# A change to a kernel

A Trainium2 kernel in Tile for eight cores. Each change is traced through the code before it is run; then its result is given, and at the end why.

## The inputs

From the reference program:

~~~python
kernel_name = 'mk_xattn_ffn_d2_seqx_r4_5e1875'
~~~

The reference program's inputs, by name, type and shape, before any split over the cores:

~~~text
x: bfloat16 [4, 512, 256]
ctx_1024: bfloat16 [4, 512, 256]
L0_xattn_Wq: bfloat16 [256, 16]
L0_xattn_bq: bfloat16 [16]
L0_xattn_Wk: bfloat16 [256, 16]
L0_xattn_bk: bfloat16 [16]
L0_xattn_Wv: bfloat16 [256, 16]
L0_xattn_bv: bfloat16 [16]
L0_xattn_Wc: bfloat16 [256, 256]
L0_xattn_bc: bfloat16 [256]
L0_xattn_Wo: bfloat16 [256, 256]
L0_xattn_bo: bfloat16 [256]
L0_ffn_gate_w: bfloat16 [8, 256]
L0_ffn_w_up: bfloat16 [8, 512, 256]
L0_ffn_w_down: bfloat16 [8, 256, 512]
L0_ffn_expert_bias: bfloat16 [8]
L1_xattn_Wq: bfloat16 [256, 256]
L1_xattn_bq: bfloat16 [256]
L1_xattn_Wk: bfloat16 [256, 256]
L1_xattn_bk: bfloat16 [256]
L1_xattn_Wv: bfloat16 [256, 256]
L1_xattn_bv: bfloat16 [256]
L1_xattn_Wo: bfloat16 [256, 256]
L1_xattn_bo: bfloat16 [256]
L1_ffn_Wg: bfloat16 [256, 12]
L1_ffn_Wup: bfloat16 [12, 256, 1024]
L1_ffn_bup: bfloat16 [12, 1024]
L1_ffn_Wdown: bfloat16 [12, 1024, 256]
L1_ffn_bdown: bfloat16 [12, 256]
~~~

## The kernel

This version passes the check below.

~~~python
from contextlib import ExitStack
from concourse import bass, mybir
from concourse.masks import make_identity
from concourse.replica_groups import CoreAddress, get_dma_mask_from_physical, logical_to_physical_core_id
BF = mybir.dt.bfloat16
F16 = mybir.dt.float16
F32 = mybir.dt.float32
U32 = mybir.dt.uint32
I32 = mybir.dt.int32
ALU = mybir.AluOpType
ACT = mybir.ActivationFunctionType
AX = mybir.AxisListType
ET = mybir.EngineType
def input_shard_spec():
    b = ("core_a", "core_b")
    return {"x": (b, None, None), "ctx_1024": (b, None, None)}
def kernel(tc, ins, outs):
    nc = tc.nc
    ins = {k: v[tuple(slice(None) for _ in v.shape)] for k, v in ins.items()}
    out = outs[0][:, :, :]
    with ExitStack() as st:
        cp = st.enter_context(tc.sbuf_pool(name="const", bufs=1))
        wp = st.enter_context(tc.sbuf_pool(name="work", bufs=2))
        dp = st.enter_context(tc.tile_pool(name="scratch", bufs=1, space=bass.MemoryType.DRAM))
        psx = ExitStack()
        ps = psx.enter_context(tc.psum_pool(name="psA", bufs=2))
        turn = [0]
        def bank(tag, dt=F32):
            return ps.tile([128, 512 if dt == F32 else 1024], dt, tag=tag, name=tag, bufs=2)
        def sps(dt=F32):
            turn[0] += 1
            return bank("s" if turn[0] % 2 else "c", dt)
        def op(dt=F32):
            return bank("o", dt)
        def sm(dt=F32):
            return bank("m", dt)
        half = nc.sync.partition_id() % 2
        ctx = cp.tile([128, 4, 256], BF, name="ctx", tag="ctx")
        nc.scalar.dma_start(out=ctx[:], in_=ins["ctx_1024"][0].rearrange("(b p) d -> p b d", p=128))
        xb = cp.tile([128, 2, 256], BF, name="xb")
        xv = ins["x"][0].rearrange("(t i two) d -> two i t d", t=2, two=2)
        nc.sync.dma_start(out=xb[:], in_=xv[bass.ds(half, 1)].rearrange("o i t d -> (o i) t d"))
        w0 = cp.tile([128, 2, 48], BF, name="w0")
        for i, n in enumerate(("Wk", "Wq", "Wv")):
            (nc.scalar if i < 2 else nc.sync).dma_start(out=w0[:, :, 16 * i:16 * i + 16], in_=ins["L0_xattn_" + n].rearrange("(k p) n -> p k n", p=128))
        def mat(name, eng=nc.sync):
            t = cp.tile([128, 2, ins[name].shape[1]], BF, name="m_" + name, tag="m_" + name)
            eng.dma_start(out=t[:], in_=ins[name].rearrange("(k p) n -> p k n", p=128))
            return t
        Wc0 = mat("L0_xattn_Wc")
        Wo0 = mat("L0_xattn_Wo")
        ident = cp.tile([128, 128], BF, name="ident")
        make_identity(nc, ident[:])
        b0c = cp.tile([16, 3], BF, name="b0c")
        for i, n in enumerate(("bk", "bq", "bv")):
            nc.gpsimd.dma_start(out=b0c[:, i:i + 1], in_=ins["L0_xattn_" + n].unsqueeze(1))
        bcv = cp.tile([128, 4], BF, name="bcv")
        nc.gpsimd.dma_start(out=bcv[:, 0:2], in_=ins["L0_xattn_bc"].rearrange("(k p) -> p k", p=128), allow_slow_non_contiguous=True)
        wu0 = cp.tile([128, 2, 8, 512], BF, name="wu0", tag="wu0")
        wd0 = cp.tile([128, 4, 8, 256], BF, name="wd0", tag="wd0")
        for e in range(8):
            nc.sync.dma_start_transpose(out=wu0[:, :, e, :], in_=ins["L0_ffn_w_up"][e])
            nc.sync.dma_start_transpose(out=wd0[:, :, e, :], in_=ins["L0_ffn_w_down"][e])
            if e == 0:
                Wk1 = mat("L1_xattn_Wk")
            elif e == 1:
                Wv1 = mat("L1_xattn_Wv")
            elif e == 2:
                Wq1 = mat("L1_xattn_Wq")
            elif e == 3:
                Wo1 = mat("L1_xattn_Wo")
        Wg1 = mat("L1_ffn_Wg")
        zero = cp.tile([128, 512], BF, name="zero")
        nc.vector.memset(zero[:].bitcast(F32), 0.0)
        mhalf = cp.tile([128, 1], F32, name="mhalf")
        nc.vector.memset(mhalf[:], -0.5)
        ones = cp.tile([1, 1], BF, name="ones")
        nc.vector.memset(ones[:], 1.0)
        allone = cp.tile([128, 128], BF, name="allone")
        nc.vector.memset(allone[:], 1.0)
        bdp = cp.tile([128, 256], BF, name="bdp")
        nc.vector.memset(bdp[:], 0.0)
        bupp = cp.tile([128, 128], BF, name="bupp")
        nc.vector.memset(bupp[:], 0.0)
        nc.sync.dma_start(out=bdp[0:12, :], in_=ins["L1_ffn_bdown"][:, :])
        nc.sync.dma_start(out=bupp[0:96, :], in_=ins["L1_ffn_bup"].rearrange("e (m p) -> (e m) p", p=128))
        wu1, wd1 = [], []
        for e in range(12):
            t = cp.tile([128, 2, 1024], BF, name=f"wu1_{e}")
            nc.sync.dma_start(out=t[:], in_=ins["L1_ffn_Wup"][e].rearrange("(k p) n -> p k n", p=128))
            wu1.append(t)
            t = cp.tile([128, 8, 256], BF, name=f"wd1_{e}")
            nc.sync.dma_start(out=t[:], in_=ins["L1_ffn_Wdown"][e].rearrange("(k p) n -> p k n", p=128))
            wd1.append(t)
        wpad = []
        for nm_ in ("k", "q"):
            t = cp.tile([128, 2, 16, 32], BF, name="wpad_" + nm_, tag="wpad_" + nm_)
            bt = cp.tile([1, 16, 32], BF, name="bpad_" + nm_)
            nc.vector.memset(t[:].rearrange("p a b c -> p (a b c)").bitcast(F32), 0.0)
            nc.gpsimd.memset(bt[:].rearrange("p a b -> p (a b)").bitcast(F32), 0.0)
            if nm_ == "k":
                nc.gpsimd.memset(bt[:, :, 0:1], 1.0)
            wpad.append((t, bt))
        kbd = cp.tile([128, 16, 512], BF, name="kbd", tag="kbd")
        for g in range(2):
            nc.gpsimd.memset(kbd[:, 4 * g:4 * g + 4].rearrange("p a b -> p (a b)").bitcast(F32), 0.0)
        mv = cp.tile([128, 2, 2], F32, name="mv")
        ve = cp.tile([128, 2], F32, name="ve")
        rs = cp.tile([128, 2], F32, name="rs")
        stt = cp.tile([128, 2, 6], F32, name="stt")
        xn = cp.tile([128, 2, 256], BF, name="xn")
        xTs = [cp.tile([128, 2, 256], BF, name=f"xT{i}") for i in range(2)]
        def ln(x, t):
            nc.vector.bn_stats(stt[:, t, :], x[:, t, :])
            nc.vector.bn_aggr(mv[:, t, :], stt[:, t, :])
            last = nc.vector.tensor_scalar_add(ve[:, t:t + 1], mv[:, t, 1:2], 1e-5)
            nc.gpsimd.tensor_tensor(rs[:, t:t + 1], ve[:, t:t + 1], mhalf[:], op=ALU.pow)
            nc.vector.tensor_scalar(out=xn[:, t, :], in0=x[:, t, :], scalar1=mv[:, t, 0:1], scalar2=rs[:, t:t + 1], op0=ALU.subtract, op1=ALU.mult)
            return last
        def tr(a, dst, t):
            p = sm(BF)
            for k in range(2):
                nc.tensor.transpose(p[:, k * 128:k * 128 + 128], a[:, t, k * 128:(k + 1) * 128], ident[:])
            nc.vector.tensor_copy(dst[:, :, t * 128:(t + 1) * 128], p[:, 0:256].rearrange("p (k n) -> p k n", k=2))
        def keep(n, src):
            j = bank("s")
            for _ in range(n):
                nc.tensor.matmul(j[:, 0:src.shape[-1]], lhsT=zero[:, 0:128], rhs=src, start=True, stop=True)
        keep(6, zero[:])
        ctxT = cp.tile([128, 2, 512], BF, name="ctxT", tag="ctxT")
        for k in range(2):
            p = sm(BF)
            for b in range(4):
                nc.tensor.transpose(p[:, b * 128:(b + 1) * 128], ctx[:, b, k * 128:(k + 1) * 128], ident[:])
            nc.scalar.copy(ctxT[:, k, :], p[:, 0:512])
        for t in range(2):
            nc.vector.bn_stats(stt[:, t, :], xb[:, t, :])
            nc.vector.bn_aggr(mv[:, t, :], stt[:, t, :])
        nc.vector.tensor_scalar_add(ve[:], mv[:, :, 1], 1e-5)
        nc.gpsimd.tensor_tensor(rs[:], ve[:], mhalf[:].to_broadcast([128, 2]), op=ALU.pow)
        for t in range(2):
            nc.vector.tensor_scalar(out=xn[:, t, :], in0=xb[:, t, :], scalar1=mv[:, t, 0:1], scalar2=rs[:, t:t + 1], op0=ALU.subtract, op1=ALU.mult)
        b0f = cp.tile([16, 3], F32, name="b0f")
        nc.gpsimd.tensor_copy(b0f[:], b0c[:])
        p = sm()
        for k in range(2):
            nc.tensor.matmul(p[0:16, :], lhsT=w0[:, k, 0:16], rhs=ctxT[:, k, :], start=(k == 0), stop=(k == 1))
        k0T = cp.tile([16, 512], BF, name="k0T")
        nc.scalar.activation(out=k0T[:], in_=p[0:16, :], func=ACT.Identity, bias=b0f[:, 0:1])
        (wkp, bkp), (wqp, bqp) = wpad
        def pad(i, w_):
            t, bt = wpad[i]
            nc.gpsimd.tensor_copy(t[:, :, :, 1:17], w_[:].rearrange("p k (h i) -> p k h i", i=16))
            nc.gpsimd.tensor_copy(bt[:, :, 1:17], brow[:, i, :].rearrange("p (h i) -> p h i", i=16))
        brow = cp.tile([1, 2, 256], BF, name="brow")
        nc.gpsimd.dma_start(out=brow[:, 0, :], in_=ins["L1_xattn_bk"].unsqueeze(0))
        bob = cp.tile([128, 2, 256], BF, name="bob")
        nc.gpsimd.dma_start(out=bob[:, 0, :], in_=ins["L0_xattn_bo"].partition_broadcast(128))
        gw = cp.tile([8, 256], BF, name="gw")
        nc.gpsimd.dma_start(out=gw[:], in_=ins["L0_ffn_gate_w"][:, :])
        ssel = cp.tile([128, 16], F32, name="ssel")
        nc.vector.reduce_sum(ssel[:], ident[:].rearrange("p (h i) -> p i h", i=16), axis=AX.X)
        sselb = cp.tile([128, 16], BF, name="sselb")
        nc.vector.tensor_copy(sselb[:], ssel[:])
        q0T = cp.tile([16, 256], BF, name="q0T")
        nm = cp.tile([128, 2], F32, name="nm")
        sums = cp.tile([128, 2], F32, name="sums")
        P0 = cp.tile([128, 2, 512], BF, name="P0", tag="P0")
        xT = xTs[0]
        def attn0(t):
            tr(xn, xT, t)
            p = sm()
            for k in range(2):
                nc.tensor.matmul(p[0:16, 0:128], lhsT=w0[:, k, 16:32], rhs=xT[:, k, t * 128:(t + 1) * 128], start=(k == 0), stop=(k == 1))
            nc.vector.tensor_scalar(out=q0T[:, t * 128:(t + 1) * 128], in0=p[0:16, 0:128], scalar1=b0f[:, 1:2], scalar2=0.25, op0=ALU.add, op1=ALU.mult)
            S = sps()
            nc.tensor.matmul(S[:], lhsT=q0T[:, t * 128:(t + 1) * 128], rhs=k0T[:], start=True, stop=True)
            nc.vector.tensor_reduce(out=nm[:, t:t + 1], in_=S[:], axis=AX.X, op=ALU.max, negate=True)
            nc.scalar.activation(out=P0[:, t, :], in_=S[:], func=ACT.Exp, bias=nm[:, t:t + 1], accum_out=sums[:, t:t + 1])
        p = op()
        for m in range(2):
            for k in range(2):
                nc.tensor.matmul(p[:, 16 * m:16 * m + 16], lhsT=Wc0[:, k, m * 128:(m + 1) * 128], rhs=sselb[:], start=(k == 0), stop=(k == 1))
        wcs = cp.tile([128, 2, 16], BF, name="wcs")
        nc.vector.tensor_copy(wcs[:].rearrange("p a b -> p (a b)"), p[:, 0:32])
        p = op()
        for k in range(2):
            nc.tensor.matmul(p[0:16, 0:256], lhsT=wcs[:, k, :], rhs=Wo0[:, k, :], start=(k == 0), stop=(k == 1))
        weff = cp.tile([16, 256], BF, name="weff")
        nc.vector.tensor_copy(weff[:], p[0:16, 0:256])
        p = op()
        for k in range(2):
            nc.tensor.matmul(p[0:16, :], lhsT=w0[:, k, 32:48], rhs=ctxT[:, k, :], start=(k == 0), stop=(k == 1))
        v0T = cp.tile([16, 512], BF, name="v0T")
        nc.scalar.copy(v0T[:], p[0:16, :])
        p = op()
        for k in range(2):
            nc.tensor.matmul(p[:, 0:256], lhsT=bcv[:, k:k + 1].to_broadcast([128, 128]), rhs=Wo0[:, k, :], start=(k == 0), stop=False)
        nc.tensor.matmul(p[:, 0:256], lhsT=b0c[:, 2:3].to_broadcast([16, 128]), rhs=weff[:], start=False, stop=True)
        bsum = cp.tile([128, 256], F32, name="bsum")
        nc.vector.tensor_tensor(bsum[:], p[:, 0:256], bob[:, 0, :], op=ALU.add)
        xr = cp.tile([128, 2, 256], F32, name="xr", tag="xa")
        for t in range(2):
            nc.gpsimd.tensor_tensor(xr[:, t, :], xb[:, t, :], bsum[:], op=ALU.add)
        attn0(0)
        attn0(1)
        vw = cp.tile([128, 4, 256], BF, name="vw", tag="x2")
        for b2 in range(2):
            p = op()
            for bb in range(2):
                b = b2 * 2 + bb
                nc.tensor.matmul(p[:, bb * 256:bb * 256 + 256], lhsT=v0T[:, b * 128:(b + 1) * 128], rhs=weff[:], start=True, stop=True)
            nc.vector.tensor_copy(vw[:, b2 * 2:b2 * 2 + 2, :].rearrange("p a b -> p (a b)"), p[:])
        PT = cp.tile([128, 4, 256], BF, name="PT", tag="q1")
        rinv = cp.tile([128, 2], F32, name="rinv")
        def pt0(t):
            p = sm(BF)
            for b in range(4):
                nc.tensor.transpose(p[:, b * 128:b * 128 + 128], P0[:, t, b * 128:(b + 1) * 128], ident[:])
            nc.vector.tensor_copy(PT[:, :, t * 128:(t + 1) * 128], p[:, 0:512].rearrange("p (b n) -> p b n", b=4))
            nc.vector.reciprocal(rinv[:, t:t + 1], sums[:, t:t + 1])
        pt0(0)
        pt0(1)
        p = op(BF)
        for k in range(2):
            nc.tensor.transpose(p[:, k * 8:k * 8 + 8], gw[:, k * 128:(k + 1) * 128], ident[0:8, 0:8])
        gwT = cp.tile([128, 2, 8], BF, name="gwT")
        nc.vector.tensor_copy(gwT[:].rearrange("p a b -> p (a b)"), p[:, 0:16])
        iota8 = cp.tile([128, 12], F32, name="iota8")
        nc.gpsimd.iota(iota8[:], pattern=[[1, 12]], base=0, channel_multiplier=0, allow_small_or_imprecise_dtypes=True)
        bqk = cp.tile([128, 2, 4], F32, name="bqk")
        def pad_bias(i):
            pad(i, (Wk1, Wq1)[i])
            p = sm()
            for g in range(4):
                nc.tensor.matmul(p[:, g:g + 1], lhsT=wpad[i][1][:, 4 * g:4 * g + 4, :].rearrange("p a b -> p (a b)"), rhs=ones[:], start=True, stop=True)
            nc.vector.tensor_scalar_mul(bqk[:, i, :], p[:, 0:4], (1.0, 0.25)[i])
        k1T = cp.tile([128, 4, 512], BF, name="k1T", tag="k1T")
        v1 = cp.tile([128, 4, 16, 17], BF, name="v1")
        def keys(g):
            p = op()
            for k in range(2):
                nc.tensor.matmul(p[:], lhsT=wkp[:, k, 4 * g:4 * g + 4, :].rearrange("p a b -> p (a b)"), rhs=ctxT[:, k, :], start=(k == 0), stop=(k == 1))
            nc.scalar.activation(out=k1T[:, g, :], in_=p[:], func=ACT.Identity, bias=bqk[:, 0, g:g + 1])
        def kspread(g):
            for j in range(4):
                nc.gpsimd.tensor_copy(kbd[32 * j:32 * j + 32, 4 * g + j, :], k1T[32 * j:32 * j + 32, g, :])
        Gm = cp.tile([128, 4, 128], BF, name="Gm")
        jsel = cp.tile([128, 4], BF, name="jsel")
        fl1 = cp.tile([128, 1], BF, name="fl1")
        flag = cp.tile([1, 1], I32, name="flag")
        def bound_gram():
            p = sm()
            for g in range(4):
                for a in range(3):
                    w_ = (wqp[:, a] if a < 2 else bqp)[:, 4 * g:4 * g + 4, :].rearrange("p a b -> p (a b)")
                    nc.tensor.matmul(p[:, g * 128:(g + 1) * 128], lhsT=w_, rhs=w_, start=(a == 0), stop=(a == 2))
            for j in range(4):
                r_ = slice(32 * j, 32 * j + 32)
                nc.scalar.copy(Gm[r_, :, r_], p[r_, :].rearrange("p (g c) -> p g c", g=4)[:, :, r_])
        def bound_keys(g):
            p = op()
            nc.tensor.matmul(p[:], lhsT=Gm[:, g, :], rhs=k1T[:, g, :], start=True, stop=True)
            nc.scalar.copy(kg[g], p[:])
            nc.gpsimd.tensor_tensor(kg[g], kg[g], k1T[:, g, :], op=ALU.mult)
        SAFE = 1.0
        def bound_flag():
            p = sm()
            for b in range(4):
                for g in range(4):
                    nc.tensor.matmul(p[:, 16 * b + 4 * g:16 * b + 4 * g + 4], lhsT=kg[g][:, b * 128:(b + 1) * 128], rhs=jsel[:], start=True, stop=True)
            nc.vector.reduce_max(fl1[:], p[:, 0:64], axis=AX.X)
            p = sm(BF)
            nc.tensor.transpose(p[0:1, 0:128], fl1[:], ident[:])
            fm = cp.tile([1, 1], F32, name="fm")
            nc.vector.reduce_max(fm[:], p[0:1, 0:128], axis=AX.X)
            nc.vector.tensor_scalar(out=flag[:], in0=fm[:], scalar1=SAFE, scalar2=0.5, op0=ALU.is_le, op1=ALU.is_lt)
        fl = []
        def true_max(t):
            gp = nc.gpsimd
            if not fl:
                fl.append(nc.values_load_multi_w_load_instructions(flag[0:1, 0:1], engines=(ET.Pool,), min_val=0, max_val=1, skip_runtime_bounds_check_because="a comparison result")[1][0])
            nb = 2 * (t + 1)
            qc = slice(t * 128, (t + 1) * 128)
            with tc.If(fl[0]):
                rows = [cp.tile([128, 8, 128], BF, name=f"rows{t}{i}", tag=tag) for i, tag in enumerate(("ctx", "wpad_k"))]
                sa = cp.tile([128, 4, 128], F32, name=f"sa{t}", tag="ctxT")
                tm = cp.tile([128, 4, 128], F32, name=f"tm{t}", tag="xc")
                kk = cp.tile([128, 4, 16], BF, name=f"kk{t}", tag="kk")
                mb = cp.tile([1, 128], BF, name=f"mb{t}", tag="mb")
                kd = dp.tile([128, 4, 512], BF, name=f"kd{t}")
                qd = dp.tile([128, 4, 128], BF, name=f"qd{t}")
                md = dp.tile([4, 128], F32, name=f"md{t}")
                gp.dma_start(out=kd[:], in_=k1T[:])
                gp.dma_start(out=qd[:], in_=q1[:, :, qc])
                S, T = sa[:, 0:nb], tm[:, 0:nb]
                for h in range(16):
                    g, j = h // 4, h % 4
                    for b in range(nb):
                        gp.dma_start(out=kk[:, b, :], in_=kd[32 * j + 1:32 * j + 17, g, b * 128:(b + 1) * 128].rearrange("i k -> k i"), allow_slow_non_contiguous=True)
                    for i in range(16):
                        if i % 8 == 0:
                            gp.dma_start(out=rows[i // 8][:], in_=qd[32 * j + 1 + i:32 * j + 9 + i, g, :].partition_broadcast(128))
                        gp.tensor_tensor(T if i else S, kk[:, 0:nb, i:i + 1].to_broadcast([128, nb, 128]), rows[i // 8][:, i % 8:i % 8 + 1, :].to_broadcast([128, nb, 128]), op=ALU.mult)
                        if i:
                            gp.tensor_tensor(S, S, T, op=ALU.add)
                    gp.tensor_tensor(S[:, 2 * t, 0:64], S[:, 2 * t, 0:64], mask[:, 0:64], op=ALU.add)
                    gp.tensor_tensor(S[:, 2 * t + 1, 64:128], S[:, 2 * t + 1, 64:128], mask[:, 64:128], op=ALU.add)
                    gp.tensor_scalar_add(S[:, 2 * t + 1, 0:64], S[:, 2 * t + 1, 0:64], -1e30)
                    gp.tensor_reduce(out=T[0:1], in_=S, axis=AX.C, op=ALU.max)
                    for b in range(nb):
                        gp.dma_start(out=md[b:b + 1, :], in_=T[0:1, b, :])
                    gp.dma_start(out=S[0:nb, 0, :], in_=md[0:nb, :])
                    gp.tensor_reduce(out=T[0:1, 0, :], in_=S[0:nb, 0, :], axis=AX.C, op=ALU.max)
                    gp.tensor_scalar_mul(mb[:], T[0:1, 0, :], -1.0)
                    gp.dma_start(out=q1[32 * j:32 * j + 1, g, qc], in_=mb[:])
        def values(b):
            p = op()
            for k in range(2):
                nc.tensor.matmul(p[:, 0:256], lhsT=ctxT[:, k, b * 128:(b + 1) * 128], rhs=Wv1[:, k, :], start=(k == 0), stop=(k == 1))
            nc.scalar.copy(v1[:, b, :, 0:16], p[:, 0:256].rearrange("p (h i) -> p h i", i=16))
        pad_bias(0)
        eb = cp.tile([128, 8], BF, name="eb")
        nc.gpsimd.dma_start(out=eb[:], in_=ins["L0_ffn_expert_bias"].partition_broadcast(128))
        nc.gpsimd.dma_start(out=brow[:, 1, :], in_=ins["L1_xattn_bq"].unsqueeze(0))
        pidt = cp.tile([128, 1], U32, name="pidt")
        nc.gpsimd.dma_start(out=bcv[:, 2:4], in_=ins["L1_xattn_bv"].rearrange("(k p) -> p k", p=128), allow_slow_non_contiguous=True)
        nc.gpsimd.dma_start(out=bob[:, 1, :], in_=ins["L1_xattn_bo"].partition_broadcast(128))
        nc.gpsimd.dma_start(out=pidt[:], in_=nc.partition_id_tensor.ap().flatten()[0:1].partition_broadcast(128))
        nc.gpsimd.memset(Gm[:].rearrange("p a b -> p (a b)").bitcast(F32), 0.0)
        nc.gpsimd.memset(jsel[:], 0.0)
        for j in range(4):
            nc.gpsimd.memset(jsel[32 * j:32 * j + 32, j:j + 1], 1.0)
        for g in range(2, 4):
            nc.gpsimd.memset(kbd[:, 4 * g:4 * g + 4].rearrange("p a b -> p (a b)").bitcast(F32), 0.0)
        x1 = cp.tile([128, 2, 256], F32, name="x1", tag="xc")
        xTf = xTs[1]
        sc = cp.tile([128, 2, 8], F32, name="sc")
        bi = cp.tile([128, 2, 8], F32, name="bi")
        w2 = cp.tile([128, 2, 8], F32, name="w2")
        t8 = cp.tile([128, 2, 8], F32, name="t8")
        i8 = cp.tile([128, 2, 8], U32, name="i8")
        ws = cp.tile([128, 2, 2, 8], F32, name="ws")
        def av0(t):
            p = sm()
            for b in range(4):
                mm = nc.tensor.matmul(p[:, 0:256], lhsT=PT[:, b, t * 128:(t + 1) * 128], rhs=vw[:, b, :], start=(b == 0), stop=(b == 3))
            nc.vector.scalar_tensor_tensor(out=x1[:, t, :], in0=p[:, 0:256], scalar=rinv[:, t:t + 1], in1=xr[:, t, :], op0=ALU.mult, op1=ALU.add)
            return ln(x1, t), mm
        def gate0_mm(t):
            tr(xn, xTf, t)
            p = sm()
            for k in range(2):
                nc.tensor.matmul(p[:, 0:8], lhsT=xTf[:, k, t * 128:(t + 1) * 128], rhs=gwT[:, k, :], start=(k == 0), stop=(k == 1))
            nc.scalar.activation(out=sc[:, t, :], in_=p[:, 0:8], func=ACT.Exp, scale=-1.0)
        def gate0_sel(t):
            nc.vector.tensor_scalar_add(sc[:, t, :], sc[:, t, :], 1.0)
            nc.vector.reciprocal(sc[:, t, :], sc[:, t, :])
            nc.vector.tensor_tensor(bi[:, t, :], sc[:, t, :], eb[:], op=ALU.add)
            nc.vector.max(out=t8[:, t, :], in_=bi[:, t, :])
            nc.vector.max_index(out=i8[:, t, :], in_max=t8[:, t, :], in_values=bi[:, t, :])
            nc.vector.tensor_tensor(ws[:, t], iota8[:, 0:8].unsqueeze(1).to_broadcast([128, 2, 8]), i8[:, t, 0:2].unsqueeze(2).to_broadcast([128, 2, 8]), op=ALU.is_equal)
            nc.vector.tensor_tensor(bi[:, t, :], ws[:, t, 0, :], ws[:, t, 1, :], op=ALU.add)
            nc.vector.tensor_tensor(w2[:, t, :], bi[:, t, :], sc[:, t, :], op=ALU.mult)
            nc.vector.tensor_tensor(w2[:, t, :], w2[:, t, :], sc[:, t, :], op=ALU.mult)
        last, _ = av0(0)
        with tc.issue_after(last.ins):
            _, mm = av0(1)
        gate0_mm(0)
        x2 = cp.tile([128, 2, 256], F32, name="x2", tag="x2")
        hs = {}
        def up0(t, e):
            u = sps()
            for m in range(4):
                for k in range(2):
                    nc.tensor.matmul(u[:, m * 128:m * 128 + 128], lhsT=wu0[:, k, e, m * 128:(m + 1) * 128], rhs=xTf[:, k, t * 128:(t + 1) * 128], start=(k == 0), stop=(k == 1))
            h = wp.tile([128, 512], BF, name="h0")
            r = wp.tile([128, 512], BF, name="r0")
            if t and e in (3, 5, 7):
                nc.vector.tensor_scalar_max(r[:], u[:], 0.0)
            else:
                nc.scalar.activation(out=r[:], in_=u[:], func=ACT.Relu)
            nc.vector.tensor_tensor(h[:], r[:], r[:], op=ALU.mult)
            hs[t, e] = h
        def down0(t, e):
            h = hs.pop((t, e))
            p = sm()
            for m in range(4):
                nc.tensor.matmul(p[:, 0:256], lhsT=h[:, m * 128:m * 128 + 128], rhs=wd0[:, m, e, :], start=(m == 0), stop=(m == 3))
            nc.vector.scalar_tensor_tensor(out=x2[:, t, :], in0=p[:, 0:256], scalar=w2[:, t, e:e + 1], in1=(x1 if e == 0 else x2)[:, t, :], op0=ALU.mult, op1=ALU.add)
        hpar = cp.tile([128, 1], U32, name="hpar")
        hf = cp.tile([128, 1], F32, name="hf")
        mi = cp.tile([128, 2, 64], F32, name="mi")
        with tc.issue_after(mm.ins):
            for g in range(4):
                keys(g)
        pad_bias(1)
        bound_gram()
        kgs = [cp.tile([128, 2, 512], BF, name=f"kg{i}", tag=tag) for i, tag in enumerate(("ctx", "wpad_k"))]
        kg = [kgs[g // 2][:, g % 2, :] for g in range(4)]
        up0(0, 0)
        gate0_sel(0)
        gate0_mm(1)
        up0(0, 1)
        down0(0, 0)
        gate0_sel(1)
        for g in range(4):
            kspread(g)
        for e in range(2, 8):
            up0(0, e)
            down0(0, e - 1)
            if e < 6:
                bound_keys(e - 2)
        up0(1, 0)
        down0(0, 7)
        bound_flag()
        up0(1, 1)
        down0(1, 0)
        nc.gpsimd.memset(v1[:], 1.0)
        for b in range(4):
            values(b)
        nc.gpsimd.iota(mi[:], pattern=[[0, 2], [2, 64]], base=0, channel_multiplier=-1, allow_small_or_imprecise_dtypes=True)
        with tc.issue_after(last.ins):
            nc.vector.tensor_single_scalar(hpar[:], pidt[:], 1, op=ALU.bitwise_and)
            nc.vector.tensor_copy(hf[:], hpar[:])
            mask = cp.tile([128, 128], BF, name="mask")
            nc.vector.tensor_scalar(out=mask[:], in0=mi[:].rearrange("p a b -> p (a b)"), scalar1=hf[:, 0:1], scalar2=0.0, op0=ALU.add, op1=ALU.is_lt)
            nc.vector.tensor_scalar_mul(mask[:], mask[:], -1e30)
        bres = cp.tile([128, 256], F32, name="bres", tag="P0")
        p = sm()
        for k in range(2):
            nc.tensor.matmul(p[:, 0:256], lhsT=bcv[:, 2 + k:3 + k].to_broadcast([128, 128]), rhs=Wo1[:, k, :], start=(k == 0), stop=(k == 1))
        nc.vector.tensor_tensor(bres[:], p[:, 0:256], bob[:, 1, :], op=ALU.add)
        q1 = cp.tile([128, 4, 256], BF, name="q1", tag="q1")
        os_ = [op(), op()]
        x3 = cp.tile([128, 2, 256], F32, name="x3", tag="xa")
        on = cp.tile([128, 2, 256], BF, name="on")
        oT = xTs[0]
        PA = [cp.tile([128, 2, 256], BF, name=f"PA{i}") for i in range(3)]
        PB = [cp.tile([128, 512], BF, name=f"PB{i}", tag="m_" + n) for i, n in enumerate(("L0_xattn_Wc", "L0_xattn_Wo", "L1_xattn_Wk"))]
        for t in PA:
            nc.gpsimd.memset(t[:, :, 0:64], 0.0)
        for t in PB:
            nc.gpsimd.memset(t[:, 0:64], 0.0)
        def qproj(t):
            tr(xn, xTs[0], t)
            p = sm()
            for g in range(4):
                for k in range(2):
                    nc.tensor.matmul(p[:, g * 128:(g + 1) * 128], lhsT=wqp[:, k, 4 * g:4 * g + 4, :].rearrange("p a b -> p (a b)"), rhs=xTs[0][:, k, t * 128:(t + 1) * 128], start=(k == 0), stop=(k == 1))
            for g in range(4):
                if g % 2:
                    nc.vector.tensor_scalar(out=q1[:, g, t * 128:(t + 1) * 128], in0=p[:, g * 128:(g + 1) * 128], scalar1=0.25, scalar2=bqk[:, 1, g:g + 1], op0=ALU.mult, op1=ALU.add)
                else:
                    nc.scalar.activation(out=q1[:, g, t * 128:(t + 1) * 128], in_=p[:, g * 128:(g + 1) * 128], func=ACT.Identity, bias=bqk[:, 1, g:g + 1], scale=0.25)
        BLK = (((1, 64, 128), (0, 0, 128)), ((3, 192, 256), (2, 128, 256), (0, 128, 256), (1, 128, 256)))
        def smm(s, t, h, c):
            for n, (b, lo, hi) in enumerate(BLK[t]):
                nc.tensor.matmul(s[:, c:c + hi - lo], lhsT=kbd[:, h, b * 128:(b + 1) * 128], rhs=q1[:, h // 4, lo:hi], start=True, stop=(n > 1))
                if n < 2:
                    nc.tensor.matmul(s[:, c:c + 64], lhsT=ident[:], rhs=mask[:, 64 * n:64 * n + 64], start=False, stop=True)
                c += hi - lo
        def scores_a(h):
            s = bank("c")
            for i in range(2):
                smm(s, 0, h + i, 192 * i)
            nc.scalar.activation(out=PA[h // 2 % 3][:, :, 64:256], in_=s[:, 0:384].rearrange("p (a c) -> p a c", a=2), func=ACT.Exp)
        def scores_b(h):
            s = sps()
            smm(s, 1, h, 0)
            return nc.scalar.activation(out=PB[h % 3][:, 64:512], in_=s[:, 0:448], func=ACT.Exp)
        def attnv(t, h):
            P = PB[h % 3] if t else PA[h // 2 % 3][:, h % 2]
            blocks = (3, 2, 0, 1) if t else (1, 0)
            for n, b in enumerate(blocks):
                i = nc.tensor.matmul(os_[t][:, h * 17:h * 17 + 17], lhsT=P[:, n * 128:(n + 1) * 128], rhs=v1[:, b, h, :], start=(n == 0), stop=(n == len(blocks) - 1))
            return i
        def post_norm(t):
            ov = os_[t][:, 0:272].rearrange("p (h i) -> p h i", i=17)
            ri = wp.tile([128, 16, 1], F32, name="ri")
            nc.vector.reciprocal(ri[:], ov[:, :, 16:17])
            return nc.vector.tensor_tensor(on[:, t, :].rearrange("p (h i) -> p h i", i=16), ov[:, :, 0:16], ri[:].to_broadcast([128, 16, 16]), op=ALU.mult)
        def post_wo(t):
            tr(on, oT, t)
            p = sm()
            for k in range(2):
                nc.tensor.matmul(p[:, 0:256], lhsT=oT[:, k, t * 128:(t + 1) * 128], rhs=Wo1[:, k, :], start=(k == 0), stop=(k == 1))
            nc.vector.tensor_tensor(x3[:, t, :], p[:, 0:256], x2[:, t, :], op=ALU.add)
            ln(x3, t)
        OH = cp.tile([128, 2, 3, 12], F32, name="OH")
        GT = cp.tile([128, 2, 3, 12], F32, name="GT")
        O = cp.tile([128, 2, 12], BF, name="O")
        G = cp.tile([128, 2, 12], BF, name="G")
        pm = cp.tile([128, 2, 12], F32, name="pm")
        Rf = cp.tile([128, 2, 24], F32, name="Rf")
        cnt = [cp.tile([1, 24], I32, name=f"cnt{t}") for t in range(2)]
        e3 = cp.tile([128, 2, 3], F32, name="e3")
        s3 = cp.tile([128, 2], F32, name="s3")
        slot = cp.tile([128, 2, 3], F32, name="slot")
        cwb = cp.tile([128, 2, 12], BF, name="cwb")
        sw = cp.tile([128, 2, 6], F32, name="sw")
        iob = iota8[:].unsqueeze(1).to_broadcast([128, 3, 12])
        mw = cp.tile([128, 8192], BF, name="mw", tag="wd0")
        ms = mw[:, 0:3072].rearrange("p (t e n) -> p t e n", t=2, e=12)
        sc3 = mw[:, 3072:5376].rearrange("p (t j n) -> p t j n", t=2, j=3)
        swT = mw[:, 5376:6144].rearrange("p (t b n) -> p t b n", t=2, b=3)
        hx = cp.tile([128, 8192], BF, name="hx", tag="wu0")
        hh = hx[:, 0:3072].rearrange("p (b m n) -> p b m n", b=3, m=8)
        xe = hx[:, 3072:4096].rearrange("p (b k n) -> p b k n", b=4, k=2)
        yT = [cp.tile([128, 2, 512], BF, name=f"yT{t}", tag=tag) for t, tag in enumerate(("ctx", "P0"))]
        y = hx[:, 6144:7680].rearrange("p (t b n) -> p t b n", t=2, b=3)
        cwT = cp.tile([128, 256], BF, name="cwT")
        tri = cp.tile([128, 128], BF, name="tri")
        iota0 = cp.tile([128, 128], BF, name="iota0")
        iota1 = cp.tile([128, 128], BF, name="iota1")
        iota384 = cp.tile([128, 384], F16, name="iota384")
        tokw = cp.tile([128, 2, 3, 2], BF, name="tokw")
        ebase = cp.tile([128, 3], F32, name="ebase")
        nc.gpsimd.memset(cwT[:], 0.0)
        nc.gpsimd.memset(tri[:], 1.0)
        nc.gpsimd.affine_select(out=tri[:], in_=tri[:], pattern=[[1, 128]], base=0, channel_multiplier=-1, compare_op=ALU.is_gt, fill=0.0)
        nc.gpsimd.iota(iota0[:], pattern=[[1, 128]], base=0, channel_multiplier=0, allow_small_or_imprecise_dtypes=True)
        nc.gpsimd.iota(iota1[:], pattern=[[1, 128]], base=1, channel_multiplier=0, allow_small_or_imprecise_dtypes=True)
        nc.gpsimd.iota(iota384[:], pattern=[[1, 384]], base=0, channel_multiplier=0, allow_small_or_imprecise_dtypes=True)
        nc.gpsimd.iota(tokw[:, :, :, 0], pattern=[[0, 2], [0, 3]], base=0, channel_multiplier=1, allow_small_or_imprecise_dtypes=True)
        nc.gpsimd.memset(ebase[:], 2.718281828459045)
        rt = [None, None]
        def route_logits(t):
            tr(xn, xTs[1], t)
            p = sm()
            for k in range(2):
                nc.tensor.matmul(p[:, 0:12], lhsT=xTs[1][:, k, t * 128:(t + 1) * 128], rhs=Wg1[:, k, :], start=(k == 0), stop=(k == 1))
            nc.vector.max(out=t8[:, t, :], in_=p[:, 0:12])
            nc.vector.max_index(out=i8[:, t, :], in_max=t8[:, t, :], in_values=p[:, 0:12])
        def route_choice(t):
            i8b = i8[:, t, 0:3].unsqueeze(2).to_broadcast([128, 3, 12])
            with nc.allow_low_precision("counts up to 3 are exact"):
                nc.vector.tensor_tensor(OH[:, t], iob, i8b, op=ALU.is_equal)
                nc.vector.tensor_reduce(out=O[:, t, :], in_=OH[:, t].rearrange("p j e -> p e j"), axis=AX.X, op=ALU.add)
                nc.vector.tensor_tensor(GT[:, t], iob, i8b, op=ALU.is_gt)
                nc.vector.tensor_reduce(out=G[:, t, :], in_=GT[:, t].rearrange("p j e -> p e j"), axis=AX.X, op=ALU.add)
        def route_count(t):
            p = sm()
            nc.tensor.matmul(p[:, 12:24], lhsT=allone[:], rhs=O[:, t, :], start=True, stop=True)
            nc.tensor.matmul(p[:, 0:12], lhsT=tri[:], rhs=O[:, t, :], start=True, stop=True)
            nc.tensor.matmul(p[:, 24:36], lhsT=allone[:], rhs=G[:, t, :], start=True, stop=True)
            nc.vector.tensor_scalar(out=cnt[t][0:1, 0:12], in0=p[0:1, 12:24], scalar1=1.0, scalar2=128.0, op0=ALU.max, op1=ALU.min)
            nc.vector.scalar_tensor_tensor(out=pm[:, t, :], in0=p[:, 0:12], scalar=1.0, in1=O[:, t, :], op0=ALU.add, op1=ALU.mult)
            nc.vector.tensor_copy(cnt[t][0:1, 12:24], p[0:1, 24:36])
            nc.vector.tensor_copy(Rf[:, t, 0:12], p[:, 0:12])
            nc.vector.tensor_tensor(Rf[:, t, 0:12], Rf[:, t, 0:12], p[:, 24:36], op=ALU.add)
        def weights_a(t):
            nc.vector.tensor_scalar(out=e3[:, t, :], in0=t8[:, t, 0:3], scalar1=t8[:, t, 0:1], scalar2=None, op0=ALU.subtract)
            nc.gpsimd.tensor_tensor(e3[:, t, :], ebase[:], e3[:, t, :], op=ALU.pow)
        def weights_b(t):
            nc.vector.reduce_sum(s3[:, t:t + 1], e3[:, t, :], axis=AX.X)
            nc.vector.reciprocal(s3[:, t:t + 1], s3[:, t:t + 1])
            nc.vector.tensor_scalar_mul(e3[:, t, :], e3[:, t, :], s3[:, t:t + 1])
            nc.vector.tensor_copy(tokw[:, t, :, 1], e3[:, t, :])
            nc.vector.tensor_tensor(GT[:, t], OH[:, t], e3[:, t].unsqueeze(2).to_broadcast([128, 3, 12]), op=ALU.mult)
            with nc.allow_low_precision("one nonzero term per sum"):
                nc.vector.tensor_reduce(out=cwb[:, t], in_=GT[:, t].rearrange("p j e -> p e j"), axis=AX.X, op=ALU.add)
            nc.vector.tensor_tensor(OH[:, t], OH[:, t], Rf[:, t, 0:12].unsqueeze(1).to_broadcast([128, 3, 12]), op=ALU.mult)
            nc.vector.tensor_reduce(out=slot[:, t, :], in_=OH[:, t], axis=AX.X, op=ALU.add)
            for j in range(3):
                nc.vector.tensor_scalar(out=sc3[:, t, j, :], in0=iota384[:], scalar1=slot[:, t, j:j + 1], scalar2=None, op0=ALU.is_equal)
        def slots(t):
            p = sm(BF)
            nc.tensor.transpose(p[0:12, 0:128], cwb[:, t, :], ident[:])
            nc.vector.tensor_copy(cwT[0:12, t * 128:(t + 1) * 128], p[0:12, 0:128])
            p = sm()
            for b in range(3):
                for j in range(3):
                    nc.tensor.matmul(p[:, 2 * b:2 * b + 2], lhsT=sc3[:, t, j, b * 128:(b + 1) * 128], rhs=tokw[:, t, j, :], start=(j == 0), stop=(j == 2))
            nc.vector.tensor_copy(sw[:, t, :], p[:, 0:6])
            for b in range(3):
                nc.vector.tensor_scalar(out=swT[:, t, b, :], in0=iota0[:], scalar1=sw[:, t, 2 * b:2 * b + 1], scalar2=sw[:, t, 2 * b + 1:2 * b + 2], op0=ALU.is_equal, op1=ALU.mult)
        why = "counts of 128 tokens clamped to 1..128; offsets sum 3 choices of 128 tokens"
        def load(eng, t, lo, lo_v, hi_v):
            return nc.values_load_multi_w_load_instructions(cnt[t][0:1, lo:lo + 12], engines=(eng,), min_val=lo_v, max_val=hi_v, skip_runtime_bounds_check_because=why)[1]
        rP = [nc.tensor.shape_register(g % 8) for g in range(24)]
        bP = [nc.tensor.shape_register(8 + g % 8) for g in range(24)]
        oP = [nc.tensor.shape_register(16 + g % 8) for g in range(24)]
        rA = [nc.scalar.shape_register(g) for g in range(24)]
        rD = [nc.vector.shape_register(g) for g in range(24)]
        nP = [None, None]
        def shapes_pe(k):
            i = 4 * k
            n = nP[k // 3][i % 12:i % 12 + 4]
            nc.tensor.move_shape(rP[i:i + 4], [[(1, c)] for c in n])
            nc.tensor.move_shape(bP[i:i + 4], [[(0, c), (1, 4)] for c in n])
            nc.tensor.move_shape(oP[i:i + 4], [[(1, c), (128, 4)] for c in n])
        def shapes_act(t):
            n = load(ET.Activation, t, 0, 1, 128)
            for i in range(0, 12, 4):
                nc.scalar.move_shape(rA[12 * t + i:12 * t + i + 4], [[(1, c), (128, 4)] for c in n[i:i + 4]])
        def shapes_dve(t):
            n = load(ET.DVE, t, 0, 1, 128)
            for i in range(0, 12, 4):
                nc.vector.move_shape(rD[12 * t + i:12 * t + i + 4], [[(1, c), (128, 2)] for c in n[i:i + 4]])
        def offsets(t):
            offs[t] = load(ET.DVE, t, 12, 0, 384)
        def onehot(t, e):
            nc.vector.tensor_scalar(out=ms[:, t, e, :], in0=iota1[:], scalar1=pm[:, t, e:e + 1], scalar2=None, op0=ALU.is_equal)
        offs = [None, None]
        def gather(t, e):
            p = sm()
            for k in range(2):
                nc.tensor.matmul(p[:, k * 128:k * 128 + 128].shape_from_register(rP[12 * t + e]), lhsT=xn[:, t, k * 128:(k + 1) * 128], rhs=ms[:, t, e, :].shape_from_register(rP[12 * t + e]), start=True, stop=True)
            nc.vector.tensor_copy(xe[:, e % 4].shape_from_register(rD[12 * t + e]), p[:, 0:256].rearrange("p (k n) -> p k n", k=2).shape_from_register(rD[12 * t + e]))
        def up(t, e):
            for m2 in range(2):
                u = bank("c" if m2 else "s")
                u4 = u[:].rearrange("p (m n) -> p m n", m=4)
                c = e * 8 + m2 * 4
                nc.tensor.matmul(u4.shape_from_register(oP[12 * t + e]), lhsT=bupp[:], rhs=ident[:, c:c + 4].unsqueeze(2).to_broadcast([128, 4, 128]).shape_from_register(bP[12 * t + e]), start=True, stop=False)
                for mm in range(4):
                    m = m2 * 4 + mm
                    for k in range(2):
                        last = nc.tensor.matmul(u[:, mm * 128:mm * 128 + 128].shape_from_register(rP[12 * t + e]), lhsT=wu1[e][:, k, m * 128:(m + 1) * 128], rhs=xe[:, e % 4, k, :].shape_from_register(rP[12 * t + e]), start=False, stop=(mm == 3 and k == 1))
                nc.scalar.activation(out=hh[:, e % 3, m2 * 4:m2 * 4 + 4, :].shape_from_register(rA[12 * t + e]), in_=u4.shape_from_register(rA[12 * t + e]), func=ACT.Gelu, bias=zb[:])
            return last
        def down(t, e):
            p = yp[e % 2]
            for d in range(2):
                for m in range(8):
                    nc.tensor.matmul(p[:, d * 128:d * 128 + 128].shape_from_register(rP[12 * t + e]), lhsT=wd1[e][:, m, d * 128:(d + 1) * 128], rhs=hh[:, e % 3, m, :].shape_from_register(rP[12 * t + e]), start=(m == 0), stop=(m == 7))
            return nc.vector.tensor_copy(yT[t][:, :, bass.ds(offs[t][e], 128)], p[:, 0:256].rearrange("p (d n) -> p d n", d=2))
        xo = cp.tile([128, 2, 256], BF, name="xo")
        def combine(t):
            p = sm(BF)
            for b in range(3):
                for d in range(2):
                    c = b * 256 + d * 128
                    nc.tensor.transpose(p[:, c:c + 128], yT[t][:, d, b * 128:b * 128 + 128], ident[:])
            nc.vector.tensor_copy(y[:, t, 0:2].rearrange("p a b -> p (a b)"), p[:, 0:512])
            nc.scalar.copy(y[:, t, 2], p[:, 512:768])
            q = sm()
            nc.tensor.matmul(q[:, 0:256], lhsT=cwT[:, t * 128:(t + 1) * 128], rhs=bdp[:], start=True, stop=False)
            for b in range(3):
                nc.tensor.matmul(q[:, 0:256], lhsT=swT[:, t, b, :], rhs=y[:, t, b], start=False, stop=(b == 2))
            nc.vector.tensor_tensor(xo[:, t, :], q[:, 0:256], x3[:, t, :], op=ALU.add)
        ln(x2, 0)
        nc.gpsimd.tensor_tensor(x2[:, 0, :], x2[:, 0, :], bres[:], op=ALU.add)
        qproj(0)
        true_max(0)
        for e in range(2, 8):
            up0(1, e)
            down0(1, e - 1)
        down0(1, 7)
        ln(x2, 1)
        nc.gpsimd.tensor_tensor(x2[:, 1, :], x2[:, 1, :], bres[:], op=ALU.add)
        qproj(1)
        true_max(1)
        for h in range(0, 16, 2):
            scores_a(h)
            if h >= 2:
                attnv(0, h - 2)
                attnv(0, h - 1)
        attnv(0, 14)
        attnv(0, 15)
        post_norm(0)
        post_wo(0)
        route_logits(0)
        route_choice(0)
        route_count(0)
        weights_a(0)
        for h in range(16):
            last_exp = scores_b(h)
            if h >= 2:
                attnv(1, h - 2)
        attnv(1, 14)
        last_pv = attnv(1, 15)
        zb = cp.tile([128, 1], F32, name="zb")
        nc.vector.tensor_single_scalar(zb[:], PB[0][:, 64:65], -1.0, op=ALU.is_equal)
        warm = cp.tile([128, 1], F32, name="warm")
        nc.scalar.activation(out=warm[:], in_=zb[:], func=ACT.Gelu)
        for e in range(2):
            onehot(0, e)
        shapes_dve(0)
        for e in range(2, 4):
            onehot(0, e)
        last_on = post_norm(1)
        with tc.issue_after(last_exp.ins):
            shapes_act(0)
        with tc.issue_after(last_pv.ins):
            nP[0] = load(ET.PE, 0, 0, 1, 128)
            shapes_pe(0)
        gather(0, 0)
        gather(0, 1)
        yp = [op(), op()]
        for p in yp:
            nc.tensor.matmul(p[:, 0:256], lhsT=ident[:], rhs=PB[0][:, 0:1].to_broadcast([128, 256]), start=True, stop=True)
        last_up = up(0, 0)
        with tc.issue_after(last_up.ins):
            post_wo(1)
        offsets(0)
        for e in range(4, 6):
            onehot(0, e)
        for g in range(24):
            t, e = g // 12, g % 12
            if g + 2 < 24:
                gather((g + 2) // 12, (g + 2) % 12)
            if g == 0:
                shapes_pe(1)
            else:
                last_up = up(t, e)
                copied = down((g - 1) // 12, (g - 1) % 12)
                with tc.issue_after(copied.ins):
                    if g < 4:
                        onehot(0, 2 * g + 4)
                        onehot(0, 2 * g + 5)
                    elif 5 <= g < 11:
                        onehot(1, 2 * (g - 5))
                        onehot(1, 2 * (g - 5) + 1)
                    if g == 5:
                        shapes_dve(1)
                        offsets(1)
                    if g == 7:
                        weights_b(0)
                    if g == 8:
                        weights_a(1)
                    if g == 12:
                        weights_b(1)
                if g == 2:
                    with tc.issue_after(last_up.ins):
                        route_logits(1)
                    with tc.issue_after(copied.ins):
                        route_choice(1)
                if g == 3:
                    with tc.issue_after(last_up.ins):
                        route_count(1)
            if g == 5:
                shapes_act(1)
            if g == 9:
                slots(0)
                nP[1] = load(ET.PE, 1, 0, 1, 128)
            if g % 4 == 1 and 2 <= g // 4 + 1 <= 5:
                shapes_pe(g // 4 + 1)
            if g == 15:
                combine(0)
            if g == 17:
                slots(1)
        down(1, 11)
        combine(1)
        every = cp.tile([128, 2, 8, 256], BF, name="every", tag="kbd")
        ov = out.rearrange("b (t i two) d -> b i t two d", t=2, two=2)
        with tc.collective(replica_groups=[list(range(8))], shared_outs=[every[:]], sems=4) as cc:
            for arm in tc.SwitchCoreId([ET.Pool, ET.SP, ET.Activation], n=128):
                base, r = arm.logical - arm.logical % 8, arm.logical % 8
                phys = [logical_to_physical_core_id(base + i) for i in range(8)]
                root = CoreAddress.from_physical(phys[0])
                masks = [get_dma_mask_from_physical(p_, phys[0]) for p_ in phys]
                for t in range(2):
                    cc.remote_dma(every[:, t, r, :], xo[:, t, :], remote_sem=cc.sems[r // 2], dma_engine_mask=masks[r], pid=root.pnc, routing_id=root.rid)
                if r == 0:
                    for b, eng in ((0, nc.sync), (1, nc.scalar), (2, nc.sync), (3, nc.scalar)):
                        cc.wait_inc(cc.sems[b], sum(2 * bin(m_).count("1") for m_ in masks[2 * b:2 * b + 2]), acquire=[every[:, :, 2 * b:2 * b + 2]])
                        for t in range(2):
                            eng.dma_start(out=ov[b][:, t], in_=every[:, t, 2 * b:2 * b + 2, :])
        psx.close()
~~~

## The check

Each version is built for the chip and then run in the instruction-level simulator with its race detector on. The run must end, and the outputs must be finite and agree with the reference within bounds. A version can fail by a data race, a semaphore race, a deadlock, NaN or inf, wrong values, a read of memory that it has not written, or a refusal by the build. The simulator fills memory that was never written with NaN and refuses most reads of bytes that still belong to an earlier tile. Tile gives a tile its slot at its first write; tiles of one tag take their slots in the order in which the code first writes them, while other ready work may be reordered; a deadlock over slots is found when the kernel is built.

## Change 1, to the kernel above

~~~diff
--- before.py
+++ after.py
@@ -460,15 +460,17 @@
                 if n < 2:
                     nc.tensor.matmul(s[:, c:c + 64], lhsT=ident[:], rhs=mask[:, 64 * n:64 * n + 64], start=False, stop=True)
                 c += hi - lo
+        ebb = cp.tile([128, 1], F32, name="ebb")
+        nc.vector.memset(ebb[:], -84.0)
         def scores_a(h):
             s = bank("c")
             for i in range(2):
                 smm(s, 0, h + i, 192 * i)
-            nc.scalar.activation(out=PA[h // 2 % 3][:, :, 64:256], in_=s[:, 0:384].rearrange("p (a c) -> p a c", a=2), func=ACT.Exp)
+            nc.scalar.activation(out=PA[h // 2 % 3][:, :, 64:256], in_=s[:, 0:384].rearrange("p (a c) -> p a c", a=2), func=ACT.Exp, bias=ebb[:])
         def scores_b(h):
             s = sps()
             smm(s, 1, h, 0)
-            return nc.scalar.activation(out=PB[h % 3][:, 64:512], in_=s[:, 0:448], func=ACT.Exp)
+            return nc.scalar.activation(out=PB[h % 3][:, 64:512], in_=s[:, 0:448], func=ACT.Exp, bias=ebb[:])
         def attnv(t, h):
             P = PB[h % 3] if t else PA[h // 2 % 3][:, h % 2]
             blocks = (3, 2, 0, 1) if t else (1, 0)
~~~

### Trace

1. The diff, in order.
   - It adds `ebb`, a [128, 1] F32 tile in pool `const` (bufs=1, its own tag), and a VectorE memset to -84.0.
   - `scores_a` gets `bias=ebb[:]` on the Exp from PSUM tag "c" into `PA[h // 2 % 3][:, :, 64:256]`.
   - `scores_b` gets the same on the Exp from tags "s"/"c" into `PB[h % 3][:, 64:512]`.
   - No bank, index, semaphore or loop changes.

2. Is `ebb` written before it is read? `nc.vector.memset(ebb[:], -84.0)` is traced before both defs, and the first call, `scores_a(0)`, comes much later. The memset covers all 128 partitions, and Tile tracks the VectorE-to-ScalarE dependency. No other tile uses this tag, so the bytes are never reused. Closed.

3. Is the operand legal? By the Trainium skill's ScalarE page, an ACTIVATE takes bias as a per-partition [128,1] pointer and computes `func(scale * in + bias)` in fp32. The output has 128 partitions and F32 matches `zb`'s use. Closed by the shape.

4. Space. In bytes per partition:
   - `wu0`, `wd0` and `kbd` take 3 × 16384 = 49152; `wu1` and `wd1` take 24 × 4096 = 98304; together 147456.
   - The middle-sized tiles, from `ctx` to `xo`, take 55552.
   - The work pool takes 2 × (1024 + 1024 + 64) = 4224.
   - The small tiles, rounded to 32 bytes, take about 2944.

   The total is about 210176 against about 208 KiB. `ebb` adds 32, and about 2.6 KB remain.

5. Does the constant cancel? `v1` is set to 1.0 and `values` fills columns 0:16, so column 16 stays one. `attnv` puts numerator and denominator in `os_[t][:, h*17:h*17+17]`. `post_norm` takes `reciprocal(ri, ov[:, :, 16:17])` and multiplies. A common factor e^-84 is on both, so it cancels unless the range is left.

6. Range, h = 0, flag 0. `bound_gram` and `bound_keys` give |Wq k|² per head and key, biases included; `SAFE = 1.0` keeps that at most 1. The normalized row with its bias one has norm about 16, and the scale is 0.25, so |s| ≤ about 4. Then P lies between e^-88 = 6e-39 and e^-80 = 1.8e-35. At s = 0, P = 3.3e-37, above fp32's and bf16's smallest normal 1.18e-38, as bf16 shares the fp32 exponent. Only s below about -3.3 is subnormal; the bound is worst-case alignment, while an unaligned normalized row gives s of about 0.25 in spread.

7. Range, flag 1. `true_max` writes minus the row maximum into `q1[32 * j:32 * j + 1, g, qc]`, the row facing the constant-one key column. The largest entry is then about e^-84, whatever the scores. Entries more than 3.3 below it become subnormal; with bf16 steps of about 9e-41 the error relative to the maximum is about 3e-4. Closed if subnormals are kept.

8. Can the reciprocal overflow? The worst case is a query that sees one key. At s = 0 it is 1/3.3e-37 = 3e36. At s = -4 it is about 1.7e38, below 3.4e38. With more keys the sum grows: 256 keys give about 8e-35. No row sum becomes zero unless a lone P is flushed, which needs s < -3.3. Masked scores of -1e30 - 84 give exact 0, as before.

9. Products P·v: with |v| < 0.035 a product such as 3.3e-37 × 0.02 = 6.6e-39 is subnormal. Gradual underflow keeps it to 1.4e-45, nothing beside the bf16 rounding of `on`. Were products flushed, each loss would be under 0.035 in units of v, possibly enough to move a close top-3 choice. The Trainium skill does not say how TensorE treats subnormal products; this stays a small risk.

10. Other readers of PB and PA. `zb` compares `PB[0][:, 64:65]` with -1.0; a value of about 1e-37 or 0 still gives 0, so the Gelu bias is 0. The `yp` seed reads `PB[0][:, 0:1]`, memset to 0 and untouched by the Exp. The PA/PB rotation by h is unchanged, h = 0, 8 and 15 alike, so no new hazard appears.

11. Weighing: synchronization, space and legality close. The riskiest new access is the Exp reading `ebb[:]`, closed by its memset; the riskiest arithmetic is e^-84 near the fp32 floor, closed by SAFE, the row-maximum branch and the ones column. What is left is possible flushing of subnormals, giving slightly wrong values, or a zero row sum if a lone P is flushed (step 8). The forecast is a pass.

Verdict before the run: it passes the check (chance of passing: 80 in 100).

### Result

The version passed the check.

## Why change 1 passed

A near version produced NaN or inf:

~~~text
concourse.bass_interp.WorkerFailure: Worker process crashed during simulation: 1 (exit code 1), 2 (exit code 1), 3 (exit code 1), 4 (exit code 1), 5 (exit code 1), 6 (exit code 1), 7 (exit code 1), 8 (exit code 1)
Worker 1 raised bass_rust.NonfiniteError: unnamed has 1 nonfinite elements, 0.04595588235294117%
(The other workers' errors are in this exception's `raised`, and on stderr.)
~~~

From that version to this one:

~~~diff
--- before.py
+++ after.py
@@ -462,5 +462,5 @@
                 c += hi - lo
         ebb = cp.tile([128, 1], F32, name="ebb")
-        nc.vector.memset(ebb[:], 85.0)
+        nc.vector.memset(ebb[:], -84.0)
         def scores_a(h):
             s = bank("c")
~~~

The bias multiplies every entry of P by the same factor. `memset(v1[:], 1.0)` leaves column 16 of `v1` at one, so `attnv` sums the same scaled P for the denominator, and `reciprocal(ri[:], ov[:, :, 16:17])` removes the factor. This holds only while P, its sums and the reciprocal stay in fp32 range. At -84 a score of 0 gives 3.3e-37, above the smallest normal 1.18e-38. A lone key gives a reciprocal of 3e36. `SAFE` bounds |s| near 4, and otherwise `true_max` subtracts the row maximum.

The near version differs in one constant, 85.0. Then e^85 is 8.2e36, and 42 keys at score 0 already exceed 3.4e38. One bad element at 0.04595588…% means 1 in 2176, which is 128 × 17, the shape that each `attnv` matmul writes. The likely element is a row sum in column 16. The message names neither tile nor head. The rule, a finite range on both sides of a cancelling scale, comes from the code's arithmetic and this message.

The trace in hindsight. The forecast was right. Steps 5 to 8 decided it: cancellation through the ones column, then the range of P and of the reciprocal. Recounted: e^-84 is 3.3e-37, e^-88 is 6e-39, the subnormal threshold lies at s ≈ -3.3, and 1/6e-39 ≈ 1.7e38. All agree. Step 9 rested on an unknown, how subnormal products are treated; the pass shows that nothing there exceeded the bounds in the simulator for these inputs, and the chip's treatment was not run. The lone-key flush in step 8 stays equally open on the chip. The trace named no certain second fault.

To carry over. When a constant is added inside an Exp whose factor later cancels, check both ends of fp32: the accumulated row sum for overflow, and the smallest lone term for underflow and its reciprocal for overflow.
